# A change to a kernel

A Trainium2 kernel in raw Bass. Each change is traced through the code before it is run; then its result is given, and at the end why.

## The inputs

The reference program's inputs, by name, type and shape:

~~~text
x: float32 [12500, 64]
src: int32 [200000]
dst: int32 [200000]
edge_attr_64: float32 [200000, 64]
edge_weight1: float32 [200000, 1]
L0_gnn_We1: float32 [64, 64]
L0_gnn_be1: float32 [64]
L0_gnn_We2: float32 [64, 64]
L0_gnn_be2: float32 [64]
L0_gnn_Wn1: float32 [128, 128]
L0_gnn_bn1: float32 [128]
L0_gnn_Wn2: float32 [128, 64]
L0_gnn_bn2: float32 [64]
L0_gnn_Ws1: float32 [64, 64]
L0_gnn_bs1: float32 [64]
L0_gnn_Ws2: float32 [64, 64]
L0_gnn_bs2: float32 [64]
~~~

## The kernel

This version passes the check below. Parts that the changes do not touch are left out, as marked.

~~~python
from contextlib import ExitStack
import numpy as np
import concourse.bass as bass
from concourse import mybir
from concourse.alu_op_type import AluOpType as ALU
F32 = mybir.dt.float32
BF16 = mybir.dt.bfloat16
I32 = mybir.dt.int32
U8 = mybir.dt.uint8
ACT = mybir.ActivationFunctionType
AX_X = mybir.AxisListType.X
LN2 = float(np.log(2.0))
P = 128
PAIR = 2 * P
QUAD = 2 * PAIR
W = 64
RING = 4
ARING = 16
EPS = 1e-5
def reached(i, n):
    return not isinstance(i, int) or i >= n
# ... lines 22 to 37 left out
def gnn_layer(nc, x, src, dst, edge_attr, dist, We1, be1, We2, be2, Wn1, bn1, Wn2, bn2,
              Ws1, bs1, Ws2, bs2, out):
    N, D = x.shape
    E = src.shape[0]
    F = 2 * D
    assert D == 64 and F == P and N > P
    PB = 125
    GN = 4 * PB
    NG = N // GN
# ... lines 47 to 53 left out
    NQ = -(-E // QUAD)
# ... lines 55 to 57 left out
    assert FULL == NQ - 1 and REMP > 0 and PAIR % REMP == 0 and REMP % 64 == 0
    NT = 4 * NQ
    RG = -(-NQ // P)
# ... lines 61 to 70 stand in the diff
        return P if g < RG - 1 else RL
    with ExitStack() as ctx:
        ctx.enter_context(nc.allow_non_contiguous_dma(reason="small tables"))
        def sb(name, shape, dt=F32):
            return ctx.enter_context(nc.sbuf_tensor(name, shape, dt))
        def sem(name):
            return ctx.enter_context(nc.semaphore(name))
        rel_tab = nc.dram_tensor("rel_tab", (RG * P, QUAD), U8, kind="Internal").ap()
        w_tab = nc.dram_tensor("w_tab", (1, RG * P * 2), I32, kind="Internal").ap()
        ident = sb("ident", [P, P])
        iota_i = sb("iota_i", [P, P], I32)
# ... lines 82 to 88 stand in the diff
        we1 = sb("we1", [P, D])
        we2 = sb("we2", [P, P])
        wn1 = sb("wn1", [P, 2, F])
        wn2 = sb("wn2", [P, D])
# ... lines 93 to 96 left out
        ws1d = sb("ws1d", [P, 2, 2, D])
        ws2d = sb("ws2d", [P, 2, D])
        epsb = sb("epsb", [P, 1])
# ... lines 100 to 106 stand in the diff
        bsum = sb("bsum", [P, 2, 4, D])
        brow1 = sb("brow1", [P, QUAD], BF16)
        brow2 = sb("brow2", [P, QUAD], BF16)
        biasb = sb("biasb", [P, QUAD], BF16)
        rows_i = sb("rows_i", [P, 2, RG, QUAD], I32)
        rows_d = sb("rows_d", [P, RG, QUAD])
        rel_u8 = sb("rel_u8", [P, RG, QUAD], U8)
# ... lines 114 to 120 left out
        relT = sb("relT", [P, NT])
# ... lines 122 to 133 left out
        relb = sb("relb", [P, RING, PAIR], U8)
        ohT = sb("ohT", [P, 2, PAIR])
        oh = sb("oh", [P, RING, 4, W])
        xe = sb("xe", [P, 2, 2, PAIR])
        lg = sb("lg", [P, 2, QUAD + PAIR])
        hid = sb("hid", [P, 2, QUAD + PAIR])
        gcut = sb("gcut", [P, PAIR])
        msg = sb("msg", [P, 2, 4, D])
        rows_f = [rows_i[:, 0].bitcast(F32), rows_i[:, 1].bitcast(F32), rows_d]
        w_bc = rows_i[:, 0].rearrange("p g e -> p (g e)")[:, 0:NQ * 2]
        dstT = rows_i[:, 1].rearrange("p g e -> p (g e)")[:, 0:NT].bitcast(F32)
        dst_i = rows_d[:, :, :].rearrange("p g e -> p (g e)")[:, 0:NT].bitcast(I32)
        gen_flat = sb("gen_flat", [P, 10 * P])
        gen_oh = gen_flat[:, 0:8 * P].rearrange("p (k t w) -> p k t w", k=2, w=P)
# ... lines 148 to 162 stand in the diff
        zeroed, rows_filled, consts, iotas, iota_f, dve_chain = (sem(n) for n in (
            "zeroed", "rows_filled", "consts", "iotas", "iota_f", "dve_chain"))
        src_rows, rel_rows, row_t, row_e = (sem(n) for n in ("src_rows", "rel_rows", "row_t", "row_e"))
        rel_ready, rel_stored, rel_begun, w_ready, w_stored, w_loaded = (sem(n) for n in (
            "rel_ready", "rel_stored", "rel_begun", "w_ready", "w_stored", "w_loaded"))
        span_ready, span_t, flag_ready = sem("span_ready"), sem("span_t"), sem("flag_ready")
        acc_zeroed, shifted, bias_mm, bias_ready = (sem(n) for n in ("acc_zeroed", "shifted", "bias_mm", "bias_ready"))
        w_t, w_e, b_mm, b_e = (sem(n) for n in ("w_t", "w_e", "b_mm", "b_e"))
        s_ea = [sem(f"s_ea{k}") for k in range(RING)]
        s_ga = [sem(f"s_ga{k}") for k in range(ARING)]
        s_xw = [sem(f"s_xw{k}") for k in range(RING)]
        s_rel = [sem(f"s_rel{k}") for k in range(RING)]
        xe_t, xe_e, oht_b, oh_b, z_mm, n_abs, e_abs, n_exp, e_exp, z_ln, hid_b, hg_mm, gc_b, msg_b, sc_mm, flushed = (
            sem(n) for n in ("xe_t", "xe_e", "oht_b", "oh_b", "z_mm", "n_abs", "e_abs", "n_exp", "e_exp", "z_ln", "hid_b",
                             "hg_mm", "gc_b", "msg_b", "sc_mm", "flushed"))
        g_wbc, g_dst, g_idx, g_begun, g_a, g_rel, g_src = (sem(n) for n in (
# ... lines 179 to 186 stand in the diff
            return v.rearrange("(a f) -> a f", a=1)
        def col(v):
# ... lines 189 to 195 left out
        def _(sp):
# ... lines 197 to 222 left out
            def load_rel(q, u):
# ... lines 224 to 226 left out
                for k in range(2):
                    pair = rel_tab[bass.ds(q, 1), k * PAIR:(k + 1) * PAIR]
                    sp.dma_start(relb[k * W:(k + 1) * W, u, :], pair.broadcast_to([W, PAIR])).then_inc(s_rel[u], 16)
            def load_xw(q, u, firsts):
                if reached(q, RING):
                    sp.wait_ge(w_t, q - (RING - 1))
                for k in range(2):
                    sp.dma_start(xw[k * W:(k + 1) * W, u, :], x[bass.ds(firsts[k], W), :]).then_inc(s_xw[u], 16)
# ... lines 235 to 240 left out
            def load_x():
                xv = x.rearrange("(g p b) d -> p g (b d)", p=PB, b=4)
                xg = xs[:, :, :].rearrange("p (g b) d -> p g (b d)", b=4)
                for n in range(NS):
                    some = slice(GS * n, GS * (n + 1))
                    sp.dma_start(xg[0:PB, some, :], xv[:, some, :]).then_inc(ld_x, 16)
            sp.wait_ge(w_loaded, 16)
            sp.wait_ge(rel_stored, 16)
            def fast_step(q, u):
                if isinstance(q, int):
                    firsts = [sp.value_load(w_all[0:1, q * 2 + k:q * 2 + k + 1], min_val=0, max_val=N - W)
                              for k in range(2)]
                else:
                    _, firsts = nc.values_load_multi_w_load_instructions(
                        w_all[0:1, bass.ds(q * 2, 2)], engines=(mybir.EngineType.SP,), min_val=0, max_val=N - W)
                load_rel(q, u)
                load_xw(q, u, firsts)
                if reached(q, RING):
                    load_ea(q, u)
            def general_step(q, u):
# ... lines 261 to 263 left out
                sp.dma_start(gen_idx[:, 0:4], srcT[:, bass.ds(q * 4, 4)]).then_inc(g_idx, 16)
                sp.dma_start(gen_idx[:, 4:8], dst_i[:, bass.ds(q * 4, 4)]).then_inc(g_idx, 16)
                if reached(q, RING):
                    load_ea(q, u)
            def store(g):
                sp.wait_ge(y_out, g + 1)
                rows = out[bass.ds(g * GN, GN), :].rearrange("(p b) d -> p (b d)", b=4)
                sp.dma_start(rows, xs[0:PB, bass.ds(g * 4, 4), :].rearrange("p b d -> p (b d)")).then_inc(s_out, 16)
            general = general_of(sp)
            with sp.If(general):
                sp.wait_ge(g_src, 1)
                sp.dma_start(w_bc, w_tab[:, 0:NQ * 2].broadcast_to([P, NQ * 2])).then_inc(g_wbc, 16)
                load_x()
                steps(sp, 0, NQ, RING, RING, general_step, tail=1)
                with sp.Fori(0, EARLY) as g:
                    store(g)
            with sp.Else():
                for q in range(RING):
                    fast_step(q, q)
                load_x()
                ahead = NODE0 + STEPS
# ... lines 285 to 291 stand in the diff
                    if q == TAIL0 + STEPS - 1:
                        store(EARLY - 1)
            for g in range(EARLY, NG):
                store(g)
            sp.wait_ge(s_out, 16 * NG)
        @block.gpsimd
        def _(pool):
# ... lines 299 to 302 left out
            pool.iota(iota_i[:, :], pattern=[[1, P]], base=0, channel_multiplier=0).then_inc(iotas, 1)
            pool.iota(iota_pi[:, :], pattern=[[1, 1]], base=0, channel_multiplier=1).then_inc(iotas, 1)
            def gather_rows(to, idx, done):
                for t in range(4):
                    pool.indirect_dma_start(to[:, t % 2, t // 2, :], None, x,
                                            bass.IndirectOffsetOnAxis(ap=idx[:, t:t + 1], axis=0)).then_inc(done, 16)
            def fast_step(q):
                if q % P == 0:
                    pool.wait_ge(row_e, 1 if q == 0 else 2 * RG + q // P + 1)
                if q >= ARING:
                    pool.wait_ge(xe_t, q - (ARING - 1))
                gather_rows(ga[:, q % ARING], srcT[:, 4 * q:4 * q + 4], s_ga[q % ARING])
# ... lines 315 to 333 left out
        def _(pe):
            pe.wait_ge(consts, 2)
            def transpose_rows(k, g, n):
                rows = rows_of(g)
                if n >= 2:
                    pe.wait_ge(row_e, n - 1)
                for t in range(4):
                    first = (t // 2) * PAIR + t % 2
                    mm = pe.transpose(ps[:, 6 + n % 2, t * P:t * P + rows],
                                      rows_f[k][0:rows, g, first:first + PAIR - 1:2], ident[0:rows, 0:rows])
                mm.then_inc(row_t, 1)
# ... lines 345 to 347 left out
            pe.transpose(ps[0:1, 5, 0:P], spanmax[:, 0:1], ident[:, :]).then_inc(span_t, 1)
# ... lines 349 to 362 left out
            pe.matmul(ps[:, 7, 2 * D:3 * D], shift[0:D, 2, :], ws2[0:D, :], start=True, stop=True).then_inc(bias_mm, 1)
# ... lines 364 to 366 left out
            def window_landed(q, u):
                pe.wait_ge(s_xw[u], per_ring(q, u, RING, 32))
                if reached(q, 1):
                    pe.wait_ge(w_e, q)
                if isinstance(q, int) and 1 <= q < 3:
# ... lines 372 to 379 stand in the diff
                u = v % RING
                pe.wait_ge(s_ea[u], per_ring(q, u, RING, 16) + (16 if isinstance(q, int) and q == NQ - 1 else 0))
                pe.wait_ge(s_ga[v], per_ring(q, v, ARING, 64))
                if reached(q, 1):
                    pe.wait_ge(xe_e, q)
                for k in range(2):
                    pe.transpose(ps_xe[:, k * P:(k + 1) * P], ea[:, u, k, :], ident[:, :])
                for j in range(2):
                    mm = pe.transpose(ps_xe[:, PAIR + j * P:PAIR + (j + 1) * P],
                                      ga[:, v, j, :, :].rearrange("p k d -> p (k d)"), ident[:, :])
                mm.then_inc(xe_t, 1)
            def window_share(q, u):
                pe.wait_ge(w_e, q + 1)
                if reached(q, 1):
                    pe.wait_ge(b_e, q)
                pe.matmul(ps_b, xwT[:, u % 2, :], wn1[0:D, 1, :], start=True, stop=True).then_inc(b_mm, 1)
            def gates_in(u, slot):
                for j in range(2):
                    half = slice(j * D, (j + 1) * D)
                    for k in range(2):
# ... lines 400 to 406 stand in the diff
                pe.wait_ge(oht_b, q + 1)
                pe.wait_ge(b_e, q + 1)
                for end in range(2):
                    for k in range(2):
                        half = slice(k * D, (k + 1) * D)
# ... lines 412 to 427 stand in the diff
                                   start=False, stop=(j == 1), skip_group_check=True)
                mm.then_inc(hg_mm, 1)
            def back(q, u):
                pe.wait_ge(oh_b, q + 1)
                pe.wait_ge(msg_b, q + 1)
                if reached(q, 1):
                    pe.wait_ge(flushed, q)
                for j in range(2):
                    for k in range(2):
                        mm = pe.matmul(ps_s[k * D:(k + 1) * D, 0:W], msg[:, u % 2, 2 * k + j, :],
# ... lines 438 to 459 stand in the diff
            def fast_step(s, v, node=None):
                known = isinstance(s, int)
                u = v % RING
                if known and s == 0:
                    for q in range(3):
                        window_landed(q, q)
                        window_turned(q)
                        if q < 2:
# ... lines 468 to 476 stand in the diff
                    transposes(s + 1, (v + 1) % ARING)
                if not known or s + 3 < NQ:
# ... lines 479 to 488 stand in the diff
                if reached(q, 1):
                    pe.wait_ge(xe_e, q)
                for k in range(2):
                    pe.transpose(ps_xe[:, k * P:(k + 1) * P], ea[:, u, k, :], ident[:, :])
                for end in range(2):
                    for j in range(2):
                        mm = pe.transpose(ps[:, 4 + end, PAIR + j * P:PAIR + (j + 1) * P],
                                          ga[:, end, j, :, :].rearrange("p k d -> p (k d)"), ident[:, :])
                mm.then_inc(xe_t, 1)
                pe.wait_ge(xe_e, q + 1)
                if reached(q, 2):
                    pe.wait_ge(hid_b, q - 1)
                for end in range(2):
                    for k in range(2):
                        half = slice(k * D, (k + 1) * D)
# ... lines 504 to 510 stand in the diff
                        pe.wait_ge(g_oh[k], q * (SB // 2) + b + 1)
                        pe.wait_ge(g_add[1 - k], q * (SB // 2) + b + 1)
                        for t in range(4):
                            mm = pe.matmul(ps_s[0:D, 0:P], msg[:, u % 2, t, :], gen_oh[:, k, t, :],
                                           start=(t == 0), stop=(t == 3))
                        mm.then_inc(g_mm[k], 1)
            general = general_of(pe)
            with pe.If(general):
                steps(pe, 0, NQ, RING, RING, general_step, tail=1)
                pe.wait_ge(flushed, NQ)
                with pe.Fori(0, NG) as g:
                    node_hidden(g)
                    node_out(g)
            with pe.Else():
                steps(pe, 0, NODE0, ARING, ARING, fast_step)
# ... lines 526 to 533 stand in the diff
        @block.scalar
        def _(act):
            act.preload_act_table_set("sigmoid_and_others")
            def evacuate_rows(to, g, n):
                act.wait_ge(row_t, n + 1)
                rows = rows_of(g)
                tv = to[:, 4 * P * g:4 * (P * g + rows)].rearrange("p (r t) -> p t r", t=4)
# ... lines 541 to 543 left out
            act.copy(tv, pv).then_inc(row_e, 1)
# ... lines 545 to 552 left out
            act.dma_start(wn2[:, :], Wn2).then_inc(ld_w, 16)
            act.dma_start(we2s[:, :], We2).then_inc(ld_w, 16)
            act.dma_start(bn1c[:, :], col(bn1)).then_inc(ld_w, 16)
            for h in range(2):
                half = slice(h * D, (h + 1) * D)
                act.dma_start(be1c[half, :], col(be1)).then_inc(ld_w, 16)
                act.dma_start(bs1c[half, :], col(bs1)).then_inc(ld_w, 16)
# ... lines 560 to 563 left out
            for h, v in enumerate((bn2, be2)):
                act.dma_start(brow[:, h, :], row(v).broadcast_to([P, D])).then_inc(ld_b, 16)
# ... lines 566 to 572 stand in the diff
            act.wait_ge(w_ready, 1)
            act.dma_start(w_tab.rearrange("a (g p c) -> p (a g) c", p=P, c=2), w_i[:, :, :]).then_inc(w_stored, 16)
            act.wait_ge(rel_ready, 1)
            act.dma_start(rel_tab.rearrange("(g p) e -> p g e", p=P), rel_u8[:, :, :]).then_inc(rel_stored, 16)
            for g in range(RG):
                tv, pv = evacuate_rows(relT, g, 1 + g)
                act.copy(tv, pv).then_inc(row_e, 1)
            act.wait_ge(w_stored, 16)
            act.dma_start(w_all[:, :], w_tab[:, 0:NQ * 2]).then_inc(w_loaded, 16)
            for r in range(RG):
                tv, pv = evacuate_rows(cutT, r, RG + 1 + r)
                act.activation(tv, pv, ACT.Sigmoid, bias=cutb[:, 0:1], scale=-5.0).then_inc(row_e, 1)
            act.preload_act_table_set("natural_log_exp_and_others")
            for r in range(1, RG):
                tv, pv = evacuate_rows(srcT, r, 2 * RG + r)
                act.copy(tv, pv).then_inc(row_e, 1)
            act.wait_ge(ld_w, 16 * 10)
            def evacuate(q, u):
# ... lines 591 to 593 left out
                act.copy(xe[:, u % 2, :, :].rearrange("p h e -> p (h e)"), ps_xe[:, :]).then_inc(xe_e, 1)
            def sizes(q, u):
# ... lines 596 to 599 left out
                act.activation(lg[:, u % 2, 0:QUAD].rearrange("p (k e) -> p k e", k=2), z[:, :, 0:PAIR],
                               ACT.Abs, bias=bn1c[:, 0:1]).then_inc(n_abs, 1)
                act.activation(lg[:, u % 2, QUAD:QUAD + PAIR].rearrange("p (j e) -> p j e", j=2), z[:, :, PAIR:PAIR + P],
                               ACT.Abs, bias=be1c[:, 0:1]).then_inc(e_abs, 1)
            def logs(q, u):
# ... lines 605 to 609 left out
                act.wait_ge(n_exp, q + 1)
# ... lines 611 to 632 stand in the diff
                act.activation(lgn[:, :], lgn[:, :], ACT.Ln, bias=1.0).then_inc(h_ln, 1)
            def node_square(g):
                act.wait_ge(y_add, g + 1)
                act.activation(sq[0:PB, :, :], xs[0:PB, bass.ds(g * 4, 4), :], ACT.Square).then_inc(y_sq, 1)
            def node_root(g):
                act.wait_ge(y_sum, g + 1)
                act.activation(lvar[0:PB, :], svar[0:PB, :], ACT.Ln, bias=epsb[0:PB, 0:1], scale=1.0 / D).then_inc(v_ln, 1)
# ... lines 640 to 646 stand in the diff
                if off == 6:
                    node_root(g)
            general = general_of(act)
# ... lines 650 to 655 stand in the diff
            with act.Else():
# ... lines 657 to 668 stand in the diff
                node_root(NG - 1)
        @block.vector
        def _(dve):
            chain = [0]
            def link(ins):
                chain[0] += 1
                ins.then_inc(dve_chain, 1)
                dve.wait_ge(dve_chain, chain[0])
# ... lines 677 to 683 left out
            dve.memset(biasb[:, :], 0.0)
            dve.memset(ones_b[:, :], 1.0)
            dve.memset(shift[:, :, :], -LN2).then_inc(zeroed, 1)
            dve.wait_ge(ld_src[0], 16)
            dve.tensor_copy(rows_f[0][:, 0, :], rows_i[:, 0, 0, :]).then_inc(src_rows, 1)
# ... lines 689 to 695 stand in the diff
            link(dve.tensor_scalar(lim[:, :], lim[:, :], GN * (NG - 1) + W - 1.0, None, ALU.min))
            dve.wait_ge(ld_dst, 16 * N_DST)
            link(dve.tensor_copy(rows_f[1][:, :, :], rows_i[:, 1, :, :]))
            drows = rows_f[1][:, :, :].rearrange("p g (k e) -> p g k e", k=2)
            dve.tensor_reduce(dmax[:, :, 0, :], drows, AX_X, ALU.max)
            link(dve.tensor_reduce(dmin[:, :, :], drows, AX_X, ALU.min))
            link(dve.tensor_scalar(dmin[:, :, :], dmin[:, :, :], float(N - W), None, ALU.min))
# ... lines 703 to 711 left out
            for k in range(2):
                ins = dve.tensor_copy(rel_u8[:, :, k * PAIR:(k + 1) * PAIR].rearrange("p g (j e) -> p g j e", j=2),
                                      rows_f[1][:, :, k * PAIR:(k + 1) * PAIR].rearrange("p g (e j) -> p g j e", j=2))
            ins.then_inc(rel_ready, 1)
            dve.wait_ge(span_t, 1)
            link(dve.tensor_reduce(flagf[0:1, 0:1], ps[0:1, 5, 0:P], AX_X, ALU.max))
            dve.tensor_scalar(flag_i[0:1, 0:1], flagf[0:1, 0:1], W - 0.5, None, ALU.is_gt).then_inc(flag_ready, 1)
            dve.wait_ge(ld_src[1], 16 * 4)
            dve.tensor_copy(rows_f[0][:, 1:RG - 1, :], rows_i[:, 0, 1:RG - 1, :])
# ... lines 721 to 727 stand in the diff
            dve.wait_ge(bias_mm, 1)
            dve.wait_ge(ld_b, 16 * 4)
            link(dve.tensor_tensor(brow[:, :, :].rearrange("p h d -> p (h d)"), ps[:, 7, 0:2 * D],
                                   brow[:, :, :].rearrange("p h d -> p (h d)"), ALU.add))
            link(dve.tensor_tensor(bs2r[:, :], ps[:, 7, 2 * D:3 * D], bs2r[:, :], ALU.add))
            link(dve.tensor_copy(bsum[:, :, :, :], brow[:, :, :].unsqueeze(2).broadcast_to([P, 2, 4, D])))
            bflat = bsum[:, :, :, :].rearrange("p h k d -> p (h k d)")
            link(dve.tensor_copy(brow1[:, :], bflat))
            link(dve.tensor_tensor(bflat, bflat, brow1[:, :], ALU.subtract))
            link(dve.tensor_copy(brow2[:, :], bflat))
            link(dve.tensor_tensor(bflat, bflat, brow2[:, :], ALU.subtract))
            dve.tensor_copy(biasb[0:1, :], brow1[0:1, :])
            dve.tensor_copy(biasb[32:33, :], brow2[32:33, :])
            dve.tensor_copy(biasb[64:65, :], bflat[64:65, :]).then_inc(bias_ready, 1)
            link(dve.tensor_reduce(bmean[:, :], bs2r[:, :], AX_X, ALU.add))
            link(dve.tensor_scalar(bmean[:, :], bmean[:, :], 1.0 / D, None, ALU.mult))
            dve.tensor_scalar(bs2r[:, :], bs2r[:, :], bmean[:, 0:1], None, ALU.subtract)
            link(dve.tensor_reduce(ws2m[:, :], ws2[:, :], AX_X, ALU.add))
            link(dve.tensor_scalar(ws2m[:, :], ws2m[:, :], 1.0 / D, None, ALU.mult))
            for h in range(2):
# ... lines 748 to 755 stand in the diff
            def quad_cols(q):
                return bass.ds(q * 4, 4)
            def pick(q, u):
                dve.wait_ge(s_rel[u], per_ring(q, u, RING, 32))
                if reached(q, 2):
                    dve.wait_ge(z_mm, q - 1)
                dve.tensor_scalar(ohT[:, u % 2, :], relb[:, u, :], iota_p[:, 0:1], None,
# ... lines 763 to 770 stand in the diff
            def window_share(q, u):
# ... lines 772 to 786 stand in the diff
                    dve.wait_ge(hg_mm, q - 1)
                dve.scalar_tensor_tensor(
                    out=hid[:, u % 2, 0:QUAD].rearrange("p (k e) -> p k e", k=2),
                    in0=ps[:, 2 * (u % 2):2 * (u % 2) + 2, 0:PAIR], scalar=neg_b[:, 0:1],
                    in1=lg[:, u % 2, 0:QUAD].rearrange("p (k e) -> p k e", k=2), op0=ALU.max, op1=ALU.add)
                dve.scalar_tensor_tensor(
# ... lines 793 to 809 stand in the diff
                if isinstance(q, int):
                    firsts[:] = [dve.value_load(w_all[0:1, q * 2 + k:q * 2 + k + 1], min_val=0, max_val=N - W)
                                 for k in range(2)]
                else:
                    _, firsts[:] = nc.values_load_multi_w_load_instructions(
                        w_all[0:1, bass.ds(q * 2, 2)], engines=(mybir.EngineType.DVE,), min_val=0, max_val=N - W)
                dve.wait_ge(sc_mm, q + 1)
                if reached(q, 1):
                    dve.wait_ge(flushed, q)
                for k in range(2):
                    half = slice(k * D, (k + 1) * D)
                    ins = dve.tensor_tensor(acc[half, bass.ds(firsts[k], W)], acc[half, bass.ds(firsts[k], W)],
                                            ps_s[half, 0:W], ALU.add)
                ins.then_inc(flushed, 1)
            def fast_step(s, u, node=None):
                known = isinstance(s, int)
                if known and s == 0:
                    window_turned(0, 0)
                    window_share(0, 0)
                    window_turned(1, 1)
                    window_share(1, 1)
# ... lines 831 to 853 stand in the diff
                dve.wait_ge(x_sum, k + 1)
                dve.scalar_tensor_tensor(out=xs[0:PB, bass.ds(k * 4, 4), :], in0=xs[0:PB, bass.ds(k * 4, 4), :],
                                         scalar=2.0, in1=bs2r[0:PB, :].unsqueeze(1).broadcast_to([PB, 4, D]),
                                         op0=ALU.mult, op1=ALU.add).then_inc(x_two, 1)
                dve.wait_ge(x_two, k + 1)
                dve.scalar_tensor_tensor(
                    out=xs[0:PB, bass.ds(k * 4, 4), :],
                    in0=xmean[0:PB, bass.ds(k * 4, 4)].unsqueeze(2).broadcast_to([PB, 4, D]),
# ... lines 862 to 868 stand in the diff
                    for k in range(2):
                        done = q * SB + b * 2 + k + 1 + q
                        dve.wait_ge(g_rel, done)
                        dve.tensor_tensor(gen_oh[:, k, :, :], iota_n[:, :].unsqueeze(1).broadcast_to([P, 4, P]),
                                          gen_rel[:, k, :].unsqueeze(2).broadcast_to([P, 4, P]),
                                          ALU.is_equal).then_inc(g_oh[k], 1)
# ... lines 875 to 878 left out
                        cols = bass.ds((b * 2 + k) * P, P)
                        dve.tensor_tensor(acc[0:D, cols], acc[0:D, cols], ps_s[0:D, 0:P],
# ... lines 881 to 894 stand in the diff
                dve.wait_ge(y_sum, g + 1)
                dve.tensor_scalar(veps[0:PB, :], svar[0:PB, :], 1.0 / D, EPS, ALU.mult, ALU.add).then_inc(v_eps, 1)
            def node_scale(g):
                y, a, c = rstd[0:PB, :], rsq[0:PB, :], rcor[0:PB, :]
                dve.wait_ge(r_exp, g + 1)
                dve.scalar_tensor_tensor(out=a, in0=y, scalar=-0.5, in1=y, op0=ALU.mult, op1=ALU.mult).then_inc(r_sq, 1)
                dve.wait_ge(r_sq, g + 1)
                dve.wait_ge(v_eps, g + 1)
                dve.tensor_tensor(c, a, veps[0:PB, :], ALU.mult).then_inc(r_cor, 1)
                dve.wait_ge(r_cor, g + 1)
                dve.scalar_tensor_tensor(out=a, in0=c, scalar=1.5, in1=y, op0=ALU.add, op1=ALU.mult).then_inc(r_ready, 1)
                dve.wait_ge(r_ready, g + 1)
                rows = xs[0:PB, bass.ds(g * 4, 4), :]
                dve.tensor_tensor(rows, rows, a.unsqueeze(2).broadcast_to([PB, 4, D]), ALU.mult).then_inc(y_out, 1)
# ... lines 909 to 916 stand in the diff
                    node_scale(g)
# ... lines 918 to 920 left out
            with dve.If(general):
                dve.memset(flagf[0:1, 1:2], 0.0).then_inc(g_src, 1)
                dve.wait_ge(g_wbc, 16)
                for k in range(2):
                    dve.tensor_tensor(dstT.rearrange("p (q k j) -> p q k j", k=2, j=2)[:, :, k],
                                      relT[:, :].rearrange("p (q k j) -> p q k j", k=2, j=2)[:, :, k],
                                      w_bc.rearrange("p (q c) -> p q c", c=2)[:, :, k:k + 1].broadcast_to([P, NQ, 2]),
                                      ALU.add).then_inc(g_dst, 1)
# ... lines 929 to 940 left out
            with dve.Else():
                for s in range(RING):
                    fast_step(s, s)
                dve.wait_ge(ld_x, 16 * NS)
                with dve.Fori(1, NG + 1) as k:
                    for u in range(RING):
                        fast_step(k * RING + u, u)
                    center(k - 1)
# ... lines 949 to 957 stand in the diff
                node_add(NG - 1)
                node_sum(NG - 1)
                node_scale(NG - 1)
# ... lines 961 to 978 left out
~~~

## The check

Each version is built for the chip and then run in the instruction-level simulator with its race detector on. The run must end, and the outputs must be finite and agree with the reference within bounds. A version can fail by a data race, a semaphore race, a deadlock, NaN or inf, wrong values, a read of memory that it has not written, or a refusal by the build. The simulator fills memory that was never written with NaN and refuses most reads of bytes that still belong to an earlier tile.

## Change 1, to the kernel above

~~~diff
--- before.py
+++ after.py
@@ -61,10 +61,11 @@
     RL = NQ - (RG - 1) * P
     assert RG > 1 and RL > 1
     STEPS = 8
-    NODE0 = 204
+    NODE0 = 206
+    BACK = 4
     EARLY = NG - 3
     TAIL0 = NODE0 + STEPS * EARLY
-    assert NODE0 % RING == 0 and EARLY % 2 == 0 and TAIL0 + STEPS < NQ < TAIL0 + 2 * STEPS
+    assert NODE0 % 2 == 0 and EARLY % 2 == 0 and TAIL0 + STEPS < NQ < TAIL0 + STEPS + 3
     def group_at(s):
         return EARLY + (s - TAIL0) // STEPS, (s - TAIL0) % STEPS
     def rows_of(g):
@@ -82,7 +83,6 @@
         iota_pi = sb("iota_pi", [P, 1], I32)
         iota_n = sb("iota_n", [P, P])
         iota_p = sb("iota_p", [P, 1])
-        iota_w = sb("iota_w", [P, W], U8)
         ones_b = sb("ones_b", [P, P], BF16)
         shift = sb("shift", [P, 3, P])
         cutb = sb("cutb", [P, 1])
@@ -100,7 +100,7 @@
         be1c = sb("be1c", [P, 1])
         bn1c = sb("bn1c", [P, 1])
         bs1c = sb("bs1c", [P, 1])
-        neg_b = sb("neg_b", [P, 3])
+        neg_b = sb("neg_b", [P, 2])
         bs2r = sb("bs2r", [P, D])
         bmean = sb("bmean", [P, 1])
         brow = sb("brow", [P, 2, D])
@@ -148,15 +148,18 @@
         gen_idx = gen_flat[:, 8 * P:8 * P + 8].bitcast(I32)
         gen_rel = gen_flat[:, 9 * P:9 * P + 8].rearrange("p (k t) -> p k t", k=2)
         lgn = sb("lgn", [P, 2 * PB])
+        reln = sb("reln", [P, 2 * PB])
         hidn = sb("hidn", [P, 2 * PB])
         sq = sb("sq", [P, 4, D])
         svar, veps, lvar, rstd, rsq, rcor = (sb(n, [P, 4]) for n in ("svar", "veps", "lvar", "rstd", "rsq", "rcor"))
         ps = ctx.enter_context(nc.psum_tensor("ps", [P, 8, 512], F32))
-        ps_xe, ps_n, ps_hg, ps_s = (ps[:, b, :] for b in (4, 5, 6, 7))
+        ps_xe, ps_s = ps[:, 4, :], ps[:, 7, :]
+        ps_hg = [ps[:, 6, :], ps[:, 5, :]]
         ps_b = ps_s[:, P:2 * P]
         ps_w = ps_s[0:D, 2 * P:3 * P]
-        ps_h = ps_n[:, 0:2 * PB]
-        ps_y = ps_n[0:PB, PAIR:2 * PAIR]
+        ps_iota = ps_s[:, 3 * P:3 * P + W]
+        ps_h = ps[:, 0:2, 3 * P:3 * P + PB]
+        ps_y = ps[0:PB, 2:4, 3 * P:4 * P]
         ld_src = [sem(f"ld_src{k}") for k in range(2)]
         ld_dst, ld_dist, ld_x, ld_wn, ld_w, ld_bd, ld_b = (sem(n) for n in (
             "ld_dst", "ld_dist", "ld_x", "ld_wn", "ld_w", "ld_bd", "ld_b"))
@@ -179,8 +182,8 @@
             "g_wbc", "g_dst", "g_idx", "g_begun", "g_a", "g_rel", "g_src"))
         g_oh, g_mm, g_add = ([sem(f"{n}{k}") for k in range(2)] for n in ("g_oh", "g_mm", "g_add"))
         x_sum, x_two, xc_ready = sem("x_sum"), sem("x_two"), sem("xc_ready")
-        h_mm, h_abs, h_exp, h_ln, h_b, y_mm, y_add, y_sq, y_sum, y_out, s_out = (sem(n) for n in (
-            "h_mm", "h_abs", "h_exp", "h_ln", "h_b", "y_mm", "y_add", "y_sq", "y_sum", "y_out", "s_out"))
+        h_mm, h_abs, h_relu, h_exp, h_ln, h_b, y_mm, y_add, y_sq, y_sum, y_out, s_out = (sem(n) for n in (
+            "h_mm", "h_abs", "h_relu", "h_exp", "h_ln", "h_b", "y_mm", "y_add", "y_sq", "y_sum", "y_out", "s_out"))
         v_eps, v_ln, r_exp, r_sq, r_cor, r_ready = (sem(n) for n in ("v_eps", "v_ln", "r_exp", "r_sq", "r_cor", "r_ready"))
         block = ctx.enter_context(nc.Block())
         def row(v):
@@ -285,7 +288,7 @@
                 steps(sp, RING, ahead, 0, RING, fast_step)
                 with sp.Fori(0, EARLY - 1) as g:
                     for u in range(STEPS):
-                        fast_step(g * STEPS + (ahead + u), u % RING)
+                        fast_step(g * STEPS + (ahead + u), (ahead + u) % RING)
                     store(g)
                 for q in range(TAIL0, NQ):
                     fast_step(q, q % RING)
@@ -372,8 +375,10 @@
                     pe.wait_ge(b_e, q)
                 elif reached(q, 2):
                     pe.wait_ge(b_e, q - 1)
-                if reached(q, 6):
-                    pe.wait_ge(flushed, q - 5)
+                if reached(q, 7):
+                    pe.wait_ge(flushed, q - 6)
+                elif q >= 5:
+                    pe.wait_ge(oh_b, q - 4)
             def window_turned(u):
                 pe.transpose(ps_w, xw[:, u, :], ident[:, :]).then_inc(w_t, 1)
             def transposes(q, v):
@@ -400,7 +405,7 @@
                         mm = pe.matmul(ps[k * D:(k + 1) * D, 2 * (u % 2) + j, PAIR:PAIR + P], we1[half, :],
                                        xe[half, slot, 0, k * P:(k + 1) * P], start=True, stop=True)
                 return mm
-            def front(q, u):
+            def front(q, u, node=None):
                 pe.wait_ge(xe_e, q + 1)
                 if reached(q, 2):
                     pe.wait_ge(hid_b, q - 1)
@@ -412,16 +417,18 @@
                         weights, rows = (wn1[half, 0, :], xe[half, u % 2, 1, :]) if end == 0 else (bw[half, u, :], ohT[half, u % 2, :])
                         pe.matmul(ps[:, 2 * (u % 2) + k, 0:PAIR], weights, rows,
                                   start=(end == 0), stop=(end == 1), skip_group_check=True)
+                if node is not None:
+                    node_step(q, *node)
                 gates_in(u, u % 2).then_inc(z_mm, 1)
-            def mid(q, u):
+            def mid(q, u, hg, ring):
                 pe.wait_ge(hid_b, q + 1)
-                if reached(q, 1):
-                    pe.wait_ge(msg_b, q)
-                pe.matmul(ps_hg[:, :], ones_b[:, :], biasb[:, :], start=True, stop=False, skip_group_check=True)
+                if reached(q, ring):
+                    pe.wait_ge(msg_b, q - (ring - 1))
+                pe.matmul(hg, ones_b[:, :], biasb[:, :], start=True, stop=False, skip_group_check=True)
                 for t in range(4):
-                    pe.matmul(ps_hg[:, t * D:(t + 1) * D], hid[:, u % 2, t * P:(t + 1) * P], wn2[:, :],
+                    pe.matmul(hg[:, t * D:(t + 1) * D], hid[:, u % 2, t * P:(t + 1) * P], wn2[:, :],
                               start=False, stop=False, skip_group_check=True)
-                gates = ps_hg[:, PAIR:2 * PAIR].rearrange("p (k j d) -> p k j d", k=2, j=2)
+                gates = hg[:, PAIR:2 * PAIR].rearrange("p (k j d) -> p k j d", k=2, j=2)
                 for j in range(2):
                     mm = pe.matmul(gates[:, :, j, :], hid[:, u % 2, QUAD + j * P:QUAD + (j + 1) * P],
                                    we2[:, :].rearrange("p (k d) -> p k d", k=2),
@@ -438,22 +445,23 @@
                                        oh[:, u, 2 * k + j, :], start=(j == 0), stop=(j == 1))
                 mm.then_inc(sc_mm, 1)
             def node_hidden(g):
-                if reached(g, 1):
-                    pe.wait_ge(y_add, g)
                 sums = acc[:, bass.ds(g * GN, GN)].rearrange("f (p b) -> f b p", b=4)
                 for h in range(2):
-                    mm = pe.matmul(ps_h.rearrange("f (c p) -> f c p", c=2), ws1d[:, h, :, :].rearrange("f i d -> f (i d)"),
-                                   sums[:, 2 * h:2 * h + 2, :], start=(h == 0), stop=(h == 1))
+                    for c in range(2):
+                        mm = pe.matmul(ps_h[:, c, :], ws1d[:, h, :, :].rearrange("f i d -> f (i d)"), sums[:, 2 * h + c, :],
+                                       start=(h == 0), stop=(h == 1), skip_group_check=True)
                 mm.then_inc(h_mm, 1)
             def node_out(g):
                 pe.wait_ge(h_b, g + 1)
+                if reached(g, 1):
+                    pe.wait_ge(y_add, g)
                 for c in range(2):
-                    mm = pe.matmul(ps_y[:, c * P:(c + 1) * P], hidn[:, c * PB:(c + 1) * PB],
+                    mm = pe.matmul(ps_y[:, c, :], hidn[:, c * PB:(c + 1) * PB],
                                    ws2d[:, :, :].rearrange("f h d -> f (h d)"), start=True, stop=True)
                 mm.then_inc(y_mm, 1)
             def node_step(s, g, off):
                 if off == 0:
-                    pe.wait_ge(flushed, s - 2)
+                    pe.wait_ge(flushed, s - BACK)
                     node_hidden(g)
                 if off == 3:
                     node_out(g)
@@ -468,9 +476,7 @@
                             window_share(q, q)
                     transposes(0, 0)
                 if not known or s < NQ:
-                    front(s, u)
-                if node is not None:
-                    node_step(s, *node)
+                    front(s, u, node)
                 if not known or s + 3 < NQ:
                     window_landed(s + 3, (u + 3) % RING)
                 if not known or s + 1 < NQ:
@@ -479,10 +485,10 @@
                     window_turned((u + 3) % RING)
                 if not known or s + 2 < NQ:
                     window_share(s + 2, (u + 2) % RING)
-                if not known or s >= 2:
-                    back(s - 2, (u - 2) % RING)
+                if not known or s >= 3:
+                    back(s - 3, (u - 3) % RING)
                 if not known or 1 <= s <= NQ:
-                    mid(s - 1, (u - 1) % RING)
+                    mid(s - 1, (u - 1) % RING, ps_hg[(u - 1) % 2], 2)
             def general_step(q, u):
                 pe.wait_ge(s_ea[u], per_ring(q, u, RING, 16) + (16 if isinstance(q, int) and q == NQ - 1 else 0))
                 pe.wait_ge(g_a, q * 128 + 128)
@@ -504,7 +510,7 @@
                         pe.matmul(ps[:, 2 * (u % 2) + k, 0:PAIR], wn1[half, end, :], xe[half, end, 1, :],
                                   start=(end == 0), stop=(end == 1), skip_group_check=True)
                 gates_in(u, 0).then_inc(z_mm, 1)
-                mid(q, u)
+                mid(q, u, ps_hg[0], 1)
                 with pe.Fori(0, SB // 2) as b:
                     for k in range(2):
                         pe.wait_ge(msg_b, q + 1)
@@ -526,8 +532,9 @@
                 with pe.Fori(0, EARLY - 1, 2) as g:
                     for u in range(2 * STEPS):
                         fast_step(g * STEPS + (NODE0 + u), (NODE0 + u) % ARING, (g + u // STEPS, u % STEPS))
-                for s in range(TAIL0, NQ + 2):
+                for s in range(TAIL0, NQ + 3):
                     fast_step(s, s % ARING, group_at(s))
+                node_out(NG - 2)
                 pe.wait_ge(flushed, NQ)
                 node_hidden(NG - 1)
                 node_out(NG - 1)
@@ -566,7 +573,6 @@
             act.dma_start(bs2r[:, :], row(bs2).broadcast_to([P, D])).then_inc(ld_b, 16)
             act.wait_ge(iotas, 2)
             act.copy(iota_n[:, :], iota_i[:, :]).then_inc(iota_f, 1)
-            act.copy(iota_w[:, :], iota_i[:, 0:W]).then_inc(iota_f, 1)
             for h in range(2):
                 ins = act.activation(iota_p[h * W:(h + 1) * W, :], iota_pi[h * W:(h + 1) * W, :], ACT.Copy, bias=float(-W * h))
             ins.then_inc(iota_f, 1)
@@ -611,22 +617,28 @@
                 act.activation(ln_n, ln_n, ACT.Ln, bias=1.0)
                 act.wait_ge(e_exp, q + 1)
                 act.activation(ln_e, ln_e, ACT.Ln, bias=1.0).then_inc(z_ln, 1)
-            def fast_step(q, u):
+            def fast_step(q, u, node=None):
                 if isinstance(q, int) and q == 0:
                     evacuate(0, 0)
                 sizes(q, u)
+                if node is not None and node[1] == 0:
+                    node_sizes(node[0])
                 if not isinstance(q, int) or q + 1 < NQ:
                     evacuate(q + 1, (u + 1) % RING)
                 logs(q, u)
+                if node is not None:
+                    node_step(*node)
             def general_step(q, u):
                 act.wait_ge(xe_t, q + 1)
                 act.copy(xe[:, 0, :, :].rearrange("p h e -> p (h e)"), ps_xe[:, :])
-                act.copy(xe[:, 1, 1, :], ps_n[:, PAIR:2 * PAIR]).then_inc(xe_e, 1)
+                act.copy(xe[:, 1, 1, :], ps[:, 5, PAIR:2 * PAIR]).then_inc(xe_e, 1)
                 sizes(q, u)
                 logs(q, u)
+            def node_sizes(g):
+                act.wait_ge(h_mm, g + 1)
+                act.activation(lgn[:, :].rearrange("p (c n) -> p c n", c=2), ps_h, ACT.Abs, bias=bs1c[:, 0:1]).then_inc(h_abs, 1)
+                act.activation(reln[:, :].rearrange("p (c n) -> p c n", c=2), ps_h, ACT.Relu, bias=bs1c[:, 0:1]).then_inc(h_relu, 1)
             def node_log(g):
-                act.wait_ge(h_mm, g + 1)
-                act.activation(lgn[:, :], ps_h, ACT.Abs, bias=bs1c[:, 0:1]).then_inc(h_abs, 1)
                 act.wait_ge(h_abs, g + 1)
                 act.activation(lgn[:, :], lgn[:, :], ACT.Exp, scale=-1.0).then_inc(h_exp, 1)
                 act.wait_ge(h_exp, g + 1)
@@ -640,7 +652,7 @@
                 act.wait_ge(v_ln, g + 1)
                 act.activation(rstd[0:PB, :], lvar[0:PB, :], ACT.Exp, scale=-0.5).then_inc(r_exp, 1)
             def node_step(g, off):
-                if off == 1:
+                if off == 0:
                     node_log(g)
                 if off == 5:
                     node_square(g)
@@ -650,6 +662,7 @@
             with act.If(general):
                 steps(act, 0, NQ, RING, RING, general_step, tail=1)
                 with act.Fori(0, NG) as g:
+                    node_sizes(g)
                     node_log(g)
                     node_square(g)
                     node_root(g)
@@ -657,12 +670,11 @@
                 steps(act, 0, NODE0, RING, RING, fast_step)
                 with act.Fori(0, EARLY) as g:
                     for u in range(STEPS):
-                        fast_step(g * STEPS + (NODE0 + u), u % RING)
-                        node_step(g, u)
+                        fast_step(g * STEPS + (NODE0 + u), (NODE0 + u) % RING, (g, u))
                 for q in range(TAIL0, NQ):
-                    fast_step(q, q % RING)
-                    node_step(*group_at(q))
+                    fast_step(q, q % RING, group_at(q))
                 node_square(NG - 2)
+                node_sizes(NG - 1)
                 node_log(NG - 1)
                 node_root(NG - 2)
                 node_square(NG - 1)
@@ -689,7 +701,7 @@
             dve.wait_ge(iotas, 2)
             link(dve.tensor_copy(quad_f[:, :], iota_pi[:, :]))
             for g in range(RG):
-                past = P * g - (NODE0 - 2)
+                past = P * g - (NODE0 - BACK)
                 ins = dve.tensor_scalar(lim[:, g:g + 1], quad_f[:, :], GN / STEPS,
                                         GN / STEPS * past + GN + W - 1.0, ALU.mult, ALU.add)
             link(ins)
@@ -721,7 +733,7 @@
             dve.tensor_copy(rows_f[0][0:RL, RG - 1, :], rows_i[0:RL, 0, RG - 1, :]).then_inc(src_rows, 1)
             dve.memset(acc[:, :], 0.0).then_inc(acc_zeroed, 1)
             dve.wait_ge(ld_w, 16 * 10)
-            for n, b in enumerate((bn1c, be1c, bs1c)):
+            for n, b in enumerate((bn1c, be1c)):
                 dve.tensor_scalar(neg_b[:, n:n + 1], b[:, :], -1.0, None, ALU.mult)
                 ins = dve.tensor_scalar(shift[:, n, :], shift[:, n, :], b[:, 0:1], None, ALU.add)
             ins.then_inc(shifted, 1)
@@ -748,8 +760,9 @@
                 half = slice(h * D, (h + 1) * D)
                 dve.tensor_copy(ws1d[:, h, h, :], ws1[:, :])
                 link(dve.tensor_scalar(ws2d[half, h, :], ws2[half, :], ws2m[half, 0:1], None, ALU.subtract))
-            dve.wait_ge(iota_f, 3)
+            dve.wait_ge(iota_f, 2)
             dve.wait_ge(row_e, XCOLS)
+            link(dve.tensor_copy(ps_iota, iota_n[:, 0:W]))
             for p0, p1 in ((REMP // 2, 64), (64, P)):
                 if p0 < p1:
                     link(dve.memset(cutT[p0:p1, NT - 2:NT], 0.0))
@@ -763,8 +776,8 @@
                                   ALU.is_equal).then_inc(oht_b, 1)
             def window_turned(q, u):
                 dve.wait_ge(w_t, q + 1)
-                if reached(q, 5):
-                    dve.wait_ge(sc_mm, q - 4)
+                if reached(q, 6):
+                    dve.wait_ge(sc_mm, q - 5)
                 elif q >= 2:
                     dve.wait_ge(b_mm, q if q >= 3 else q - 1)
                 dve.tensor_copy(xwT[:, u % 2, :], ps_w).then_inc(w_e, 1)
@@ -772,15 +785,14 @@
                 dve.wait_ge(b_mm, q + 1)
                 if reached(q, RING):
                     dve.wait_ge(z_mm, q - (RING - 1))
-                if reached(q, 4):
-                    dve.wait_ge(sc_mm, q - 3)
+                if reached(q, 5):
+                    dve.wait_ge(sc_mm, q - 4)
                 dve.tensor_copy(bw[:, u, :], ps_b).then_inc(b_e, 1)
             def one_hot(q, u):
-                if reached(q, RING):
-                    dve.wait_ge(sc_mm, q - (RING - 1))
-                for t in range(4):
-                    ins = dve.tensor_scalar(oh[:, u, t, :], iota_w[:, :], relT[:, bass.ds(q * 4 + t, 1)], None, ALU.is_equal)
-                ins.then_inc(oh_b, 1)
+                if reached(q, 2):
+                    dve.wait_ge(sc_mm, q - 1)
+                dve.tensor_tensor(oh[:, u, :, :], ps_iota.unsqueeze(1).broadcast_to([P, 4, W]),
+                                  relT[:, quad_cols(q)].unsqueeze(2).broadcast_to([P, 4, W]), ALU.is_equal).then_inc(oh_b, 1)
             def hidden(q, u):
                 dve.wait_ge(z_ln, q + 1)
                 if reached(q, 2):
@@ -793,17 +805,17 @@
                     out=hid[:, u % 2, QUAD:QUAD + PAIR].rearrange("p (j e) -> p j e", j=2),
                     in0=ps[:, 2 * (u % 2):2 * (u % 2) + 2, PAIR:PAIR + P], scalar=neg_b[:, 1:2],
                     in1=lg[:, u % 2, QUAD:QUAD + PAIR].rearrange("p (j e) -> p j e", j=2), op0=ALU.max, op1=ALU.add).then_inc(hid_b, 1)
-            def message(q, u, scattered=sc_mm):
+            def message(q, u, hg, scattered=sc_mm):
                 dve.wait_ge(hg_mm, q + 1)
                 dve.tensor_tensor(gcut[:, :].rearrange("p (t d) -> p t d", d=D),
-                                  ps_hg[:, PAIR:2 * PAIR].rearrange("p (t d) -> p t d", d=D),
+                                  hg[:, PAIR:2 * PAIR].rearrange("p (t d) -> p t d", d=D),
                                   cutT[:, quad_cols(q)].unsqueeze(2).broadcast_to([P, 4, D]),
                                   ALU.mult).then_inc(gc_b, 1)
                 dve.wait_ge(gc_b, q + 1)
                 if scattered is not None:
                     if reached(q, 2):
                         dve.wait_ge(scattered, q - 1)
-                dve.tensor_tensor(msg[:, u % 2, :, :].rearrange("p t d -> p (t d)"), ps_hg[:, 0:PAIR],
+                dve.tensor_tensor(msg[:, u % 2, :, :].rearrange("p t d -> p (t d)"), hg[:, 0:PAIR],
                                   gcut[:, :], ALU.mult).then_inc(msg_b, 1)
             firsts = [None] * 2
             def flush(q, u):
@@ -831,23 +843,25 @@
                     window_turned(2, 2)
                     pick(0, 0)
                     pick(1, 1)
-                    one_hot(0, 0)
+                if node is not None and node[1] == 4:
+                    dve.wait_ge(z_ln, s)
+                    node_add(node[0])
                 if not known or 1 <= s <= NQ:
                     hidden(s - 1, (u - 1) % RING)
+                if not known or 2 <= s <= NQ + 1:
+                    message(s - 2, (u - 2) % RING, ps_hg[(u - 2) % 2])
+                if node is not None:
+                    node_step(*node)
                 if not known or s + 2 < NQ:
                     pick(s + 2, (u + 2) % RING)
-                if not known or s + 1 < NQ:
-                    one_hot(s + 1, (u + 1) % RING)
                 if not known or s + 3 < NQ:
                     window_turned(s + 3, (u + 3) % RING)
                 if not known or s + 2 < NQ:
                     window_share(s + 2, (u + 2) % RING)
-                if not known or s >= 2:
-                    flush(s - 2, (u - 2) % RING)
-                if node is not None:
-                    node_step(*node)
                 if not known or 1 <= s <= NQ:
-                    message(s - 1, (u - 1) % RING)
+                    one_hot(s - 1, (u - 1) % RING)
+                if not known or s >= 3:
+                    flush(s - 3, (u - 3) % RING)
             def center(k):
                 dve.tensor_reduce(xmean[0:PB, bass.ds(k * 4, 4)], xs[0:PB, bass.ds(k * 4, 4), :], AX_X,
                                   ALU.add).then_inc(x_sum, 1)
@@ -862,7 +876,7 @@
                     scalar=-2.0 / D, in1=xs[0:PB, bass.ds(k * 4, 4), :], op0=ALU.mult, op1=ALU.add).then_inc(xc_ready, 1)
             def general_step(q, u):
                 hidden(q, u)
-                message(q, u, None)
+                message(q, u, ps_hg[0], None)
                 link2 = q * (SB // 2)
                 dve.tensor_copy(gen_rel[:, 0, :], dstT[:, quad_cols(q)]).then_inc(g_rel, 1)
                 with dve.Fori(0, SB // 2) as b:
@@ -881,14 +895,14 @@
                                           ALU.add).then_inc(g_add[k], 1)
                 dve.memset(flagf[0:1, 1:2], 0.0).then_inc(flushed, 1)
             def node_hidden(g):
+                dve.wait_ge(h_relu, g + 1)
                 dve.wait_ge(h_ln, g + 1)
-                dve.scalar_tensor_tensor(out=hidn[:, :], in0=ps_h, scalar=neg_b[:, 2:3],
-                                         in1=lgn[:, :], op0=ALU.max, op1=ALU.add).then_inc(h_b, 1)
+                dve.tensor_tensor(hidn[:, :], reln[:, :], lgn[:, :], ALU.add).then_inc(h_b, 1)
             def node_add(g):
                 dve.wait_ge(y_mm, g + 1)
                 dve.wait_ge(xc_ready, g + 1)
                 rows = xs[0:PB, bass.ds(g * 4, 4), :].rearrange("p (h c) d -> p c h d", c=2)
-                dve.tensor_tensor(rows, ps_y.rearrange("p (c h d) -> p c h d", c=2, h=2), rows, ALU.add).then_inc(y_add, 1)
+                dve.tensor_tensor(rows, ps_y.rearrange("p c (h d) -> p c h d", h=2), rows, ALU.add).then_inc(y_add, 1)
             def node_sum(g):
                 dve.wait_ge(y_sq, g + 1)
                 dve.tensor_reduce(svar[0:PB, :], sq[0:PB, :, :], AX_X, ALU.add).then_inc(y_sum, 1)
@@ -909,8 +923,6 @@
             def node_step(g, off):
                 if off == 2:
                     node_hidden(g)
-                if off == 4:
-                    node_add(g)
                 if off == 6:
                     node_sum(g)
                 if off == 7:
@@ -949,9 +961,10 @@
                 steps(dve, (NG + 1) * RING, NODE0, 0, RING, fast_step)
                 with dve.Fori(0, EARLY) as g:
                     for u in range(STEPS):
-                        fast_step(g * STEPS + (NODE0 + u), u % RING, (g, u))
-                for s in range(TAIL0, NQ + 2):
+                        fast_step(g * STEPS + (NODE0 + u), (NODE0 + u) % RING, (g, u))
+                for s in range(TAIL0, NQ + 3):
                     fast_step(s, s % RING, group_at(s))
+                node_add(NG - 2)
                 node_sum(NG - 2)
                 node_hidden(NG - 1)
                 node_scale(NG - 2)
~~~

### Trace

1. Diff inventory.
   - NODE0 goes from 204 to 206, BACK=4 is added, and the tail assertion is tightened.
   - `iota_w` goes. `neg_b` loses its third column. `reln` is added.
   - `ps_hg` becomes banks 6 and 5. `ps_iota` is bank 7, columns 384:448. `ps_h` is banks 0,1 and `ps_y` banks 2,3, both from column 384.
   - `h_relu` is added.
   - SP, ACT and DVE slots become `(NODE0 + u) % RING`, or `(ahead + u) % RING` on SP.
   - PE: new waits in `window_landed`, `node_step` inside `front`, `back` three steps late, `mid` with two banks, loops to NQ+3, an explicit `node_out(NG - 2)`.
   - ACT: `node_sizes`, with log moved to offset 0.
   - DVE: reordered step, `one_hot` as one `tensor_tensor`, `message` two late, `flush` three late.

2. Constants. EARLY is even and NQ is TAIL0+9 or TAIL0+10. NG=25 with EARLY=22 serves as an example: TAIL0=206+176=382 and NQ=391. PE pairs start at (206+u)%16, each trip advancing 16; ACT and DVE trips advance 8, a multiple of 4. SP has ahead=214 and 21 trips, ending at 382. The peeled run to 206 has a remainder, as the old PE run to 204 with ring 16 also had; the body of `steps` is left out.

3. Do the limits still match the flush wait? `past = P * g - (NODE0 - BACK)` uses 202, and the old 204-2 was also 202. At offset 0 PE waits `flushed, s - BACK`, so at s=206 quads 0..201 are flushed. The two agree.

4. Softplus algebra. `shift[:, 2]` no longer receives bs1 and stays at -LN2. `reln + lgn` is relu(x+b)+ln(1+exp(-|x+b|)), the whole softplus, where the old max form was short by b. The values agree. The Trainium skill's ScalarE page puts relu and abs in every table set, so Relu is available there.

5. Node PSUM. At offset 0 s is even, so z(s) is in banks 0,1; at offset 3 it is in banks 2,3. In `front` the wn1 groups are closed before `node_step`, and gates start fresh afterwards. Does `start=True` damage `ps_h`? Its order is bank 0, bank 1, then bank 0 and bank 1 accumulating; no other start falls between, and the later gates clear only bits. Data stay.

6. Readers of those banks. ACT `node_sizes` follows `sizes(s)`, which follows z_mm for s, so PE has finished there. It precedes `logs`, so z_ln s+1 follows it on the FIFO; DVE `hidden(s)` and PE front(s+2), through hid_b, come later. `node_add` at offset 4 does `dve.wait_ge(z_ln, s)`, so ACT has left banks 2,3; it precedes `hidden(s-1)`, whose hid_b gates front(s+1), the next writer. Closed.

7. Reuse of node buffers. ps_h, lgn and reln for g+1 follow PE node_hidden(g+1), which follows node_out(g), which waits `h_b, g + 1`. ps_y is guarded by `y_add, g`. The general path has the same chain, with `mid(q, u, ps_hg[0], 1)` keeping the old wait msg_b q.

8. Could node waits cycle? PE front(base+3) waits h_b. DVE produces it in step base+2 after hidden(base+1), message(base), and ACT's log from step base. message(base) needs mid(base), in PE step base+1. None needs z_mm of base+3. Offset 0 needs flush(s-5), in DVE step s-2; PE supplies that before front(s). y_sq at offset 5 and y_sum at 6 follow the same direction. No cycle.

9. Bank 7 at the start. DVE step 1 ends with one_hot(0); PE step 2 `window_landed(5)` waits oh_b 1. PE step 3 landed(6) waits oh_b 2, then back(0) gives sc_mm 1. DVE step 3 turned(6) waits sc_mm 1, then reads ps_w, ps_b, ps_iota and ps_s. PE step 4 landed(7) waits flushed 1, after all of them. At DVE step 2, turned(5) waits b_mm 5, so share(4) has ended.

10. Middle trip s. PE landed(s+3) waits flushed s-3, the end of DVE step s-1; then turned(s+3), share(s+2), back(s-3). DVE turned(s+3) waits sc_mm s-2, past back(s-3). back needs one_hot(s-3) from DVE step s-2 and message(s-3) from step s-1. It runs round without a circle. mid(s-1) waits msg_b s-2, message(s-3), the last user of its bank.

11. Last trips. At PE step 388 `window_landed` is skipped, and share(390) waits only w_e 391 and b_e 390; one_hot(386) and flush(384) in DVE step 387 come after that b_e. Do they touch the same bytes? ps_b is columns 128:256, ps_iota 384:448, ps_s 0:64, so bytes are disjoint and only the bank is shared. PE first runs front(388), which needs hid_b 387, and the transposes; the timing leaves room but no line orders it. The old step had the same gap with flush(385), so this is a residual risk.

12. From 389 on, one_hot(388) waits sc_mm 387, and back(387) waits flushed 387, later than one_hot. Ordered.

13. First write of ps_iota: `link(dve.tensor_copy(ps_iota, iota_n[:, 0:W]))` follows iota_f 2, whose increments cover both iota_n and iota_p. Can PE window_turned(0) write bank 7 at that moment? It visibly waits only s_xw; PE lines just before and XCOLS are left out. Bytes are disjoint (256:384 against 384:448), and PE then stops at w_e 1, which DVE gives after the copy. Whether a setup transpose of bank 7 could overwrite ps_iota depends on XCOLS; the old code used that wait to place the cutT memset after evacuations. Open, on unseen lines.

14. Tail nodes. s=390 is offset 0 of group 23, inside front since 390<391. Offset 3 would be s=393, where front is skipped, and `node_out(NG - 2)` supplies it. DVE loop reaches offset 2 at 392; node_add(23) is explicit. ACT does square(23), sizes(24), log(24), root(23), fed by y_add 24, h_mm 25 and y_sum 24. back(390) and flush(390) run at 393, so flushed reaches NQ. Complete.

15. Operands. one_hot has one PSUM input and one SBUF input, with fp32 output to SBUF. `ps_h[:, c, :]` fits one bank per matmul. Views of ps_y and rows both give [p, c, h, d]. Legal.

16. Weighing. No certain fault emerged. The riskiest new access is the ps_iota read in bank 7 beside PE writes, closed in steady state by `pe.wait_ge(flushed, q - 6)` and `dve.wait_ge(sc_mm, q - 5)`. If it fails, a bank conflict at the first copy or in the last shares is the likeliest. The forecast is a pass.

Verdict before the run: it passes the check (chance of passing: 72 in 100).

### Result

The version failed with a data race.

~~~text
PsumBankConflict: PSUM bank conflict (core 0): PE WRITE(ps) and the earlier DVE WRITE(ps) both use PSUM bank 7, partitions 0-31, and nothing orders them: the earlier instruction is DVE instruction #57 and engine PE is only synchronized with DVE instructions through #47.
Prior Instruction I-11800 : DVE TensorCopy wait:S[row_e]>=12 out=[dt.float32@ps_set+3968:[[4096, 128], [1, 64]]] in=[dt.float32@iota_n_set:[[128, 128], [1, 64]]]  update:S[dve_chain]++1
Current Instruction I-7623 :  PE Matmult wait:S[s_xw0]>=32 out=[dt.float32@ps_set+3840:[[4096, 64], [1, 128]]] in=[dt.float32@ident_set:[[128, 128], [1, 128]], dt.float32@xw_set:[[256, 128], [1, 64]]] start_tensor_calc=True stop_tensor_calc=True is_transpose=True tile_size=(128, 64) tile_position=(0, 0)  update:S[w_t]++1
~~~

## Trying a fix

The message sets PE's first window transpose (`ps_w`, waiting `s_xw0` 32) against DVE instruction #57, the added `tensor_copy` into `ps_iota`; PE has seen DVE only through #47. Both write bank 7. Step 13 weighed disjoint bytes, but the check orders two engines' PSUM accesses by bank and quadrant; `w_e` 1 orders only later transposes. The copy increments only `dve_chain`. PE needs its completion before `window_turned(0)`, so a new semaphore is waited on there. The same slip stands in the tail: at s = NQ-3 `window_landed` is skipped, so `window_share(NQ-1)` waits for `b_e` NQ-1 only, while `one_hot(NQ-5)` and `flush(NQ-7)` follow that increment and read bank 7. It needs the count `window_landed` would have waited for: `flushed` NQ-6.

~~~diff
--- before.py
+++ after.py
@@ -170,4 +170,5 @@
             "rel_ready", "rel_stored", "rel_begun", "w_ready", "w_stored", "w_loaded"))
         span_ready, span_t, flag_ready = sem("span_ready"), sem("span_t"), sem("flag_ready")
+        iota_set = sem("iota_set")
         acc_zeroed, shifted, bias_mm, bias_ready = (sem(n) for n in ("acc_zeroed", "shifted", "bias_mm", "bias_ready"))
         w_t, w_e, b_mm, b_e = (sem(n) for n in ("w_t", "w_e", "b_mm", "b_e"))
@@ -396,4 +397,6 @@
             def window_share(q, u):
                 pe.wait_ge(w_e, q + 1)
+                if isinstance(q, int) and q == NQ - 1:
+                    pe.wait_ge(flushed, q - 5)
                 if reached(q, 1):
                     pe.wait_ge(b_e, q)
@@ -470,4 +473,5 @@
                 u = v % RING
                 if known and s == 0:
+                    pe.wait_ge(iota_set, 1)
                     for q in range(3):
                         window_landed(q, q)
@@ -763,5 +767,6 @@
             dve.wait_ge(iota_f, 2)
             dve.wait_ge(row_e, XCOLS)
-            link(dve.tensor_copy(ps_iota, iota_n[:, 0:W]))
+            dve.tensor_copy(ps_iota, iota_n[:, 0:W]).then_inc(iota_set, 1)
+            dve.wait_ge(iota_set, 1)
             for p0, p1 in ((REMP // 2, 64), (64, P)):
                 if p0 < p1:
~~~

The first wait puts every window transpose after the copy. It adds no cycle: PE already stopped at `w_e` 1, which DVE gives after the same `row_e` wait. The second puts the last share after `flush(NQ-7)`, whose scatter PE issued one step earlier, so it cannot block itself. One semaphore more is the only new resource. A fault hidden behind the early stop, in the node banks or in left-out lines, is the main risk; a pass is likelier. Chance of passing: 77 in 100.

The patched version failed with a data race.

~~~text
RaceCondition: Single-core race (core 0)
WRITE(gcut) without proper synchronization with prior op READ(gcut) which is DVE instruction #79, but this WRITE is only synchronized with DVE instructions through #78.
Prior Instruction I-12703 : DVE TensorTensor wait:S[gc_b]>=1 out=[dt.float32@msg_set:[[512, 128], [1, 256]]] in=[dt.float32@ps_set+3072:[[4096, 128], [1, 256]], dt.float32@gcut_set:[[256, 128], [1, 256]]] op=AluOpType.mult  update:S[msg_b]++1
Current Instruction I-12719 : DVE TensorTensor wait:S[hg_mm]>=2 out=[dt.float32@gcut_set:[[256, 128], [1, 256]]] in=[dt.float32@ps_set+2816:[[4096, 128], [1, 256]], dt.float32@cutT_set+4:[[1564, 128], [1, 4], [0, 64]]] op=AluOpType.mult  update:S[gc_b]++1
~~~

### A second try, on top of the first

The first fault is gone: the bank 7 conflict no longer shows, and one that it hid does. `message(0)` reads `gcut` in DVE instruction #79, the product that raises `msg_b`; `message(1)` overwrites `gcut` after `hg_mm` 2, synchronized only through #78. There is one `gcut`. Before the change `mid(q)` waited for `msg_b` q, so `hg_mm` q+1 also proved the last product finished. With two `ps_hg` banks, `mid(q, u, hg, ring)` with ring 2 waits for `msg_b` q-1, and nothing at all at q = 1, so that proof is lost. With one `gcut`, the repair must order its write after `msg_b` q. A wait in `message` supplies it and leaves `mid` its second bank; restoring the old wait in `mid` would undo that aim.

~~~diff
--- before.py
+++ after.py
@@ -813,4 +813,6 @@
             def message(q, u, hg, scattered=sc_mm):
                 dve.wait_ge(hg_mm, q + 1)
+                if reached(q, 1):
+                    dve.wait_ge(msg_b, q)
                 dve.tensor_tensor(gcut[:, :].rearrange("p (t d) -> p t d", d=D),
                                   hg[:, PAIR:2 * PAIR].rearrange("p (t d) -> p t d", d=D),
~~~

`msg_b` q is raised by an earlier instruction of DVE itself, so the wait always ends and adds no cycle, in the general branch too. Other reused DVE buffers keep their guards: `msg` and `oh` by `sc_mm`, `hid` by `hg_mm`, `ohT` by `z_mm`, `xwT` by `b_mm` or `sc_mm`. This fault came early in the run, so the node stages and the tail are still untried; that risk remains, yet their chains recount as closed. Chance of passing: 80 in 100.

The patched version passed the check.

The run confirms the waits on `iota_set` and `msg_b`, and the version passes; it was not run on a chip. The `flushed` wait in `window_share` was never tested alone. The first try says that share waits for `b_e` NQ-1 only, but `pe.wait_ge(w_e, q + 1)` stands there too; it does not order the later reads. The patch cures both reported faults; beyond them it adds only that `flushed` wait, for a pair that no run reported. It keeps both `ps_hg` banks and the single `gcut`.

## Why change 1 failed

Between two engines, PSUM order goes by bank and quadrant, as the check's message says. The Trainium skill's PSUM page agrees: TensorE and VectorE on one bank and quadrant at once raise `PSUM_COLLISION`, even at disjoint columns, and a colliding VectorE write is mostly dropped. A chip would be harmed whenever the two overlap; how often they do was not measured. Before the change the constant was `iota_w` in SBUF, so there was no such write to order.

The second fault follows the check's rule for a buffer that compute instructions of the Vector engine reuse: an overwrite needs the completion of the last read, and program order on that engine does not supply it. For `gcut` that order came by way of PE, from the old `pe.wait_ge(msg_b, q)` in `mid`. Both instructions stand in the Vector engine's one in-order queue, and the earlier one only reads `gcut`; no run here shows that a chip would get this pair wrong, so the `msg_b` wait is shown to meet the check's rule and no more.

The trace in hindsight. Step 13 went wrong. It asked the right question about `window_turned(0)`, then leaned on disjoint bytes and on PE stopping at `w_e` 1, which comes after the transpose in question. It ended as open, and step 16 still forecast a pass. Listing the DVE increments after the copy would have shown it: the first printed one for PE on the fast path is `w_e`, and DVE gives it only after `w_t`, which that same transpose raises.

Step 11 rightly saw `window_share(390)` unordered with DVE's bank 7 accesses, under its example NQ of 391. The patched version adds `pe.wait_ge(flushed, q - 5)` there, which is 385 and covers `flush(384)`. No run reported that pair. Step 11 was wrong that the old step had the same gap: with `NODE0 = 204` the old `TAIL0` is 380 in its example, so step 388 is offset 0, and there the old `pe.wait_ge(flushed, s - 2)` waits for 386, past `flush(385)`, before `window_share(390)`. The change moved offset 0 to step 390 and so opened the gap.

No step visited `gcut`. Step 10 followed the `msg_b` wait of `mid` for the PSUM bank alone, where it holds. The question to add was what else the old count had protected. The first try missed it as well, and its run showed it.

To carry over. When a constant moves from SBUF into a PSUM bank that another engine also writes, check order by bank and quadrant, not by bytes. Name the increment after the copy that the other engine awaits before its first access. When a second bank loosens a wait, list every buffer that the old count protected, those left with one slot first.
